# A change to a kernel

A Trainium2 kernel in raw Bass. Each change is traced through the code before it is run; then its result is given, and at the end why.

## The inputs

From the reference program:

~~~python
kernel_name = 'mk_decoder_preln_d1_seqx_r8_9339b6'
~~~

The reference program's inputs, by name, type and shape:

~~~text
x: float32 [16, 256, 128]
ctx_768: float32 [16, 1601, 96]
L0_attn_w_q: float32 [128, 128]
L0_attn_b_q: float32 [128]
L0_attn_w_k: float32 [128, 128]
L0_attn_b_k: float32 [128]
L0_attn_w_v: float32 [128, 128]
L0_attn_b_v: float32 [128]
L0_attn_w_out: float32 [128, 128]
L0_attn_b_out: float32 [128]
L0_xattn_Wq: float32 [128, 1024]
L0_xattn_Wk: float32 [96, 1024]
L0_xattn_Wv: float32 [96, 1024]
L0_xattn_Wo: float32 [1024, 128]
L0_xattn_bo: float32 [128]
L0_ffn_attention_mask: float32 [4, 1, 512, 512]
L0_ffn_position_ids: int32 [4, 512]
L0_ffn_router_w: float32 [128, 1]
L0_ffn_router_b: float32 [1]
L0_ffn_wq: float32 [128, 128]
L0_ffn_wk: float32 [128, 128]
L0_ffn_wv: float32 [128, 128]
L0_ffn_wo: float32 [128, 128]
L0_ffn_w1: float32 [128, 512]
L0_ffn_w2: float32 [512, 128]
L0_ffn_ln1: float32 [128]
L0_ffn_ln2: float32 [128]
~~~

## The kernel

This version passes the check below. Parts that the changes do not touch are left out, as marked.

~~~python
from collections import namedtuple
from contextlib import ExitStack
import numpy as np
import concourse.bass as bass
from concourse import mybir
F32 = mybir.dt.float32
BF16 = mybir.dt.bfloat16
F16 = mybir.dt.float16
I32 = mybir.dt.int32
ALU = mybir.AluOpType
ACT = mybir.ActivationFunctionType
AX_X = mybir.AxisListType.X
AX_XY = mybir.AxisListType.XY
P = 128
B, S, D = 16, 256, 128
T = S // P
NC, DC = 1601, 96
H, DH = 16, 64
KT = 13
KP = -(-NC // KT)
KFULL = NC - (KP - 1) * KT
EVEN_ROWS = KP // 16 * 16
HP = H // 2
QD = 4
MC = H * DC // P
QC = MC // QD
W2 = 2 * S
TILES = HP * KT
TOTAL = B * TILES
LAST_PAIRS = TOTAL // 2 - 4
F = 512
FH, FD = 16, 8
CAP = S // 8
NSEL = CAP - 1
MB, MS = 4, 512
NG = B // 4
LN_EPS, RMS_EPS = 1e-5, 1e-6
ROPE_BASE = 10000.0
PRING = 10
ERING = 12
AV_LAG = 8
ROUND_LAG = 2
LO_LAG = 4
NQ = 4
NKEY = KT * KP // NQ
EARLY = 4
SA_SCALE = float(D) ** -0.5
TURN = (6.28125, 0.00193500518798828125, 3.0199159819560e-07)
MAGIC = 1.5 * 2.0 ** 23
REST = 2.0 ** -6
KEEP = 1.0 - REST
SHIFT = 6
EXPONENT = 0x7F800000
SHIFT_ROW = 4096.0
LEAST = -3.0e38
PI = 3.1415925
Step = namedtuple("Step", "kind a i")
def self_attention(b):
    return [(k, b) for k in ("ln_stats0", "ln0", "sa_t", "sa_qk", "sa_v", "sa_s", "sa_turn", "sa_o",
                             "ln_stats1", "sa_n2", "sa_f")]
def chosen(gq):
    kinds = ((1, "c_gather"), (0, "c_rs1"), (0, "c_ra1"), (1, "c_turn"), (1, "c_qkm"), (0, "c_rope"), (1, "c_val"),
             (1, "c_tqk"), (0, "c_keys"), (1, "c_sc"), (1, "c_texp"), (0, "c_den"), (1, "c_att"), (1, "c_tatt"),
             (1, "c_po"), (0, "c_rs2"), (0, "c_ra2"), (1, "c_thid"), (1, "c_up"), (1, "c_down"))
    return [(u, (k, gq)) for u, k in kinds] + [(1, ("c_scat", gq, b4)) for b4 in range(4)]
SA_PLACES = (5, 8, 10, 12, 30, 32, 56)
SEL_PLACE = 35
TURN_PLACES = (55, 60, 62, 64)
SIGMA_PLACE = 68
CHOSEN_PLACES = (82, 83, 84, 87, 94)
LATER = {
# ... lines 72 to 77 left out
Q_LEAD, MAX_LEAD, ROW_LEAD = 38, 35, 9
FIRST_HEADS = ((2, 4, 0, 6, 8), (4, 8, 7, 19, 20), (8, 12, 20, 40, 43), (12, 16, 43, 66, 69))
def beside_plan():
    at = {}
    for gq in range(NG - 1):
        places = iter([TILES * b + k for b in range(4 * gq + 4, 4 * gq + 8) for k in CHOSEN_PLACES])
        n = 0
        for uses_bank, step in chosen(gq):
            n = next(p for p in places if p > n) if uses_bank else n + 1
            at.setdefault(n // TILES, []).append((n % TILES, step))
    return at
def transposes_of(b):
    return [("ctx_t", b, part, t0, min(t0 + 7, KT)) for part in range(2) for t0 in (0, 7)]
def context_of(b):
    return [(k, b, x) for k in ("ctx_hi", "ctx_lo") for x in range(2)]
def spread(steps, first, last):
    return [(first + k * (last - first + 1) // len(steps), step) for k, step in enumerate(steps)]
def maximum(n, ht):
    return [("diff", n, ht), ("base", n, ht), ("fold", n, ht)]
# ... lines 97 to 113 left out
        after = AV_LAG + KT + 5
# ... lines 115 to 159 left out
    def put(n, kind, *a):
        stream.append((n + shift.get(kind, 0), len(stream), (kind, *a)))
# ... lines 162 to 200 left out
SPARE = {
# ... lines 202 to 209 left out
    def __init__(self, eng):
        self.eng, self.seen = eng, {}
    def wait_ge(self, sem, value):
        if self.seen.get(id(sem), 0) < value:
            self.eng.wait_ge(sem, value)
            self.seen[id(sem)] = value
def build(nc, a, out):
    with ExitStack() as ctx:
        def sb(name, shape, dt=F32, until=ctx):
            return until.enter_context(nc.sbuf_tensor(name, shape, dt))
        sems = {}
        def sg(name):
            if name not in sems:
                sems[name] = ctx.enter_context(nc.semaphore(name))
            return sems[name]
        pe, act, dve, pool, sp = nc.tensor, nc.scalar, nc.vector, nc.gpsimd, nc.sync
        PS = ctx.enter_context(nc.psum_tensor("PS", [P, 8, 512], F32))
# ... lines 227 to 230 left out
        slots = sb("slots", [P, CAP])
        sloti = sb("sloti", [P, CAP], I32)
        headmask = sb("headmask", [P, FH])
# ... lines 234 to 239 left out
        xbo = sb("xbo", [P, P])
# ... lines 241 to 249 left out
        rbc = sb("rbc", [P, 1])
        posi = sb("posi", [P, MB, T], I32)
        msk = sb("msk", [P, MB, T, S])
        X = sb("X", [P, B * T, D])
        XW = D + 1 + FD
        X3 = sb("X3", [P, 4, T, XW])
        GT = sb("GT", [P, 4, T, CAP])
        stats = sb("stats", [P, 3, T, 6])
        mv = sb("mv", [P, 3, T, 2])
        rstd = sb("rstd", [P, 3, T])
        junk = sb("junk", [P, 8, S], BF16)
        cnt = sb("cnt", [P, 2, 3, T])
        wraw = sb("wraw", [P, 2, T])
        keep = sb("keep", [P, 2, T])
        rank = sb("rank", [P, 2, T])
# ... lines 265 to 268 left out
        XS = sb("XS", [P, XW])
# ... lines 270 to 276 left out
        QK = sb("QK", [P, 2, FH, 2, FD // 2])
        QR = sb("QR", [P, 2, FH, 2, FD // 2])
        rt = sb("rt", [P, 2, 2 * FH, FD // 2])
        fqkT = sb("fqkT", [P, 2, P])
        VX = sb("VX", [P, 4, FH // 4, 32])
        KX = sb("KX", [P, 4, FH, CAP])
        SC = sb("SC", [P, FH, CAP])
        fmx = sb("fmx", [P, FH])
        fden = sb("fden", [P, FH])
        ON = sb("ON", [P, FH, FD])
        oT = sb("oT", [P, P])
        XA = sb("XA", [P, D])
# ... lines 289 to 291 left out
        HT = spread_keys[:, 0, :].rearrange("p (f n) -> p f n", n=P)
        eT = spread_keys[:, 1, :].rearrange("p (h q) -> p h q", q=P)
        hn4 = spread_keys[:, 2, :].rearrange("p (b r k) -> p b r k", b=4, r=4)
        GS = spread_keys[:, 3, 0:T * P].rearrange("p (t q) -> p t q", q=P)
        X2T = sb("X2T", [P, 2, 2, S], F16)
        G = sb("G", [P, 2, H, DC], F16)
        M = sb("M", [P, MC, D])
        rden_u = sb("rden_u", [P, 2, 4])
        Cf = sb("Cf", [KP, KT, DC])
# ... lines 301 to 304 left out
        AH = sb("AH", [DC + 1, H * S], F16)
        AL = sb("AL", [DC, H * S], F16)
        KD = [sb(f"KD{i}", [DC, 2 * NKEY], F16) for i in range(2)]
# ... lines 308 to 310 left out
        sigma = sb("sigma", [P, 4])
        u_scale = sb("u_scale", [P, 4])
        gmx = sb("gmx", [P, 2])
        gtop = sb("gtop", [P, 2])
        gscale = sb("gscale", [P, 2])
        gkeep = sb("gkeep", [P, 2])
        gback = sb("gback", [P, 2])
        qscale = sb("qscale", [P, 2, 4, 2])
        U = [sb(f"U{i}", [P, 4, DC + 1]) for i in range(2)]
        Un = [sb(f"Un{i}", [P, T, 4, DC]) for i in range(2)]
        UT = sb("UT", [P, T, QC, P])
        pmax = sb("pmax", [P, 2, H * T])
        mh = sb("mh", [H * T, P], F16)
        xn = sb("xn", [P, T, D])
# ... lines 325 to 340 left out
        wvd = sb("wvd", [P, HP, 320], until=raw)
        raw.close()
        PF = sb("PF", [KP, PRING, W2])
        EH = sb("EH", [KP, ERING, W2], F16)
        EL = sb("EL", [KP, ERING, W2], F16)
        esum = sb("esum", [KP, ERING // 2])
        x_dram = a["x"].rearrange("b (p t) d -> p b t d", t=T)
        out_dram = out.rearrange("b (p t) d -> p b t d", t=T)
        X4 = X[:, :, :].rearrange("p (b t) d -> p b t d", t=T)
        rows = [slice(32 * b4, 32 * b4 + 32) for b4 in range(4)]
        GM_BANKS = ((2, 3, 6, 0), (4, 5, 2, 6))
        HEAD_BANKS = (7, 6, 0, 1)
        TAIL_BANKS = (0, 1, 2, 3, 4, 6, 7)
        LAST_TURN = ("turn_u", B - 1, QD - 1, 1)
        LAST_SUMS = B * HP - 1
        G2 = G[:, :, :, :].rearrange("p w (j e) c -> p w e j c", e=2)
        M_CHUNKS = [of for m in range(HP // 2)
                    for of in (((2 * m, 0),), ((2 * m, P), (2 * m + 1, -64)), ((2 * m + 1, 64),))]
        CONST_IDENT, CONST_TURNS, CONST_ALL = 5, 12, 28
        HALVES = (slice(0, 7), slice(7, KT))
        BUSY = {("sa_t", 0): 9, ("sa_qk", 0): 2, ("sa_o", 0): 1, ("sa_f", 0): 4, ("q", 0, 0): 4, ("diff", 0, 0): 3,
# ... lines 362 to 367 left out
        STREAM_BUSY = {}
        for gq in range(NG - 1):
            STREAM_BUSY |= {("base", 4 * gq + 6, 7): 7, ("c_thid", gq): 11, ("c_scat", gq, 0): 3}
        BUSY_LATER = (("sa_f", 0), ("q", 0, 0), *((k, 0, ht) for k in ("diff", "base") for ht in range(4)))
# ... lines 372 to 378 left out
        M_PLACED = {}
# ... lines 380 to 383 left out
        def rounded(p):
            if p >= LAST_PAIRS:
                return sg("eh_act"), p - LAST_PAIRS + LAST_PAIRS // 4 + 1
            return (sg("eh_act"), p // 4 + 1) if p % 4 == 0 else (sg("eh_dve"), p // 4 * 3 + p % 4)
        def lowered(p):
            return (sg("lo_dve"), p - LAST_PAIRS + 1) if p >= LAST_PAIRS else (sg("lo_pool"), p + 1)
        def bank_of(s):
            k = spare_place[(s.kind, *s.a)]
            if k < head_upto:
                return HEAD_BANKS[k % 4]
            if (s.kind, *s.a) == LAST_TURN:
                return 2
            return 7 if k < tail_from else TAIL_BANKS[(k - tail_from) % 7]
        def left(s):
            return sg(SPARE[s.kind]), s.i * (T if s.kind == "sel_row" else 1)
        def last_of_head(bank):
            return left([s for k, s in enumerate(spare[:head_upto]) if HEAD_BANKS[k % 4] == bank][-1])
        def freed(s):
            k = spare_place[(s.kind, *s.a)]
            if k == head_upto:
                return last_of_head(7)
            if (s.kind, *s.a) == LAST_TURN:
                return sg("relu"), len(fold_of)
            before = k - 4 if k < head_upto else k - 1 if k < tail_from else k - 7
            if before < 0 or tail_from <= k < tail_from + 6:
                return None
            if k == tail_from + 6:
                before = tail_from - 1
            return left(spare[before])
# ... lines 413 to 415 left out
            def bank_free(s):
                k = spare_place[(s.kind, *s.a)]
                if tail_from <= k < tail_from + 6:
                    w.wait_ge(sg("un_last"), 1)
                    w.wait_ge(sg("relu"), len(fold_of))
                    w.wait_ge(sg("fold"), len(fold_of))
                    w.wait_ge(sg("ex"), TOTAL)
                elif freed(s):
                    w.wait_ge(*freed(s))
                return bank_of(s)
            w.wait_ge(sg("const"), CONST_IDENT)
            wide = identb[:, :].rearrange("p (o c) -> p o c", o=1).to_broadcast([P, 4, P])
            def keep_busy(*step):
                bank = 6 if step in BUSY_LATER else 5
                if step in BUSY_LATER:
                    w.wait_ge(*last_of_head(6))
                for _ in range(BUSY.get(step, 0)):
                    pe.matmul(PS[:, bank, :], identb[:, :], wide, start=True, stop=True)
            def keep_busy_until_scores(n, *step):
                w.wait_ge(sg("ex"), n - 1)
                for _ in range(STREAM_BUSY[step]):
                    pe.matmul(PS[:, 4 + n % 2, :], identb[:, :], wide, start=True, stop=True)
# ... lines 438 to 759 left out
        def scalar_program():
# ... lines 761 to 768 left out
            for s in orders["act"]:
# ... lines 770 to 868 left out
                elif k == "sa_f":
                    b, = s.a
                    w.wait_ge(sg("sa_f_mm"), i)
                    act.activation(X2T[:, 0, b % 2, :], PS[:, bank_of(s), 0:S], ACT.Copy,
                                   scale=REST).then_inc(sg("x2_hi"), 1)
                elif k == "gsplit":
                    q, = s.a
                    w.wait_ge(sg("g_scale"), q + 1)
                    for even in range(2):
                        g = PS[:, GM_BANKS[q][even], :].rearrange("p (h c) -> p h c", c=P)[:, :, 0:DC]
                        act.activation(G2[:, 0, even, 4 * q:4 * q + 4, :], g, ACT.Copy,
                                       scale=gkeep[:, q:q + 1]).then_inc(sg("g_hi"), 1)
                elif k == "trig":
                    w.wait_ge(sg("trig_in"), 1)
# ... lines 883 to 899 left out
                elif k == "c_sc":
                    w.wait_ge(sg("c_scs"), i)
                    act.activation(SC[:, :, 0:NSEL], SC[:, :, 0:NSEL], ACT.Exp).then_inc(sg("c_exp"), 1)
                elif k == "c_texp":
                    w.wait_ge(sg("cte_mm"), i)
# ... lines 905 to 920 left out
        def vector_program():
            w = Waits(dve)
            dve.memset(wvd[:, :, :], 0.0).then_inc(sg("wvd_zero"), 1)
            own = 0
            def own_step():
                nonlocal own
                own += 1
                return sg("dve_step"), 1
            def own_steps():
                return sg("dve_step"), own
            def normalize(which, b, dst_of, done):
                w.wait_ge(sg(f"ln_rstd{which}"), b + 1)
                for t in range(T):
                    m = dve.tensor_scalar(dst_of(t), X[:, T * b + t, :], mv[:, which, t, 0:1],
                                          rstd[:, which, t:t + 1], ALU.subtract, ALU.mult)
                m.then_inc(sg(done), 1)
            def scale_queries(b, halves):
                j = b % 4
                w.wait_ge(sg("sigma"), b + 1)
                w.wait_ge(sg("g_scale"), halves.stop)
                dve.tensor_scalar(qscale[:, 0, j, halves], gback[:, halves], u_scale[:, j:j + 1], None, ALU.mult)
                dve.tensor_scalar(qscale[:, 1, j, halves], gback[:, halves], u_scale[:, j:j + 1], KEEP, ALU.mult,
                                  ALU.mult).then_inc(sg("q_scale"), 1)
            for s in orders["dve"]:
                k, i = s.kind, s.i
                if k == "round" and s.a[0] % 4 and s.a[0] < LAST_PAIRS:
                    n = 2 * s.a[0] + 1
                    f, r = n % PRING, n % ERING
                    w.wait_ge(sg("ex"), n + 1)
                    if n >= ERING:
                        w.wait_ge(sg("av"), n - ERING + 1)
                    dve.tensor_scalar(EH[:, r - 1:r + 1, :], PF[:, f - 1:f + 1, :], KEEP, None, ALU.mult, ALU.add,
                                      accum_out=esum[:, r // 2:r // 2 + 1]).then_inc(sg("eh_dve"), 1)
                elif k == "lo" and s.a[0] >= LAST_PAIRS:
                    n = 2 * s.a[0] + 1
# ... lines 956 to 959 left out
                    dve.tensor_tensor(EL[:, r - 1:r + 1, :], PF[:, f - 1:f + 1, :], EH[:, r - 1:r + 1, :],
                                      ALU.subtract).then_inc(sg("lo_dve"), 1)
                elif k == "keys":
                    b, = s.a
# ... lines 964 to 967 left out
                    dve.tensor_tensor(KD[b % 2][:, :], keys[:, 2 * NKEY:4 * NKEY], keys[:, 0:2 * NKEY],
                                      ALU.subtract).then_inc(sg("keys"), 1)
                elif k == "fold":
                    b, ht = s.a
# ... lines 972 to 974 left out
                    dve.tensor_tensor_reduce(out=o, in0=o, in1=PS[:, 0:2, 0:NKEY], scale=1.0, scalar=LEAST, op0=ALU.add,
                                             op1=ALU.max, accum_out=pmax[:, b % 2, ht:ht + 1]).then_inc(sg("fold"), 1)
                elif k == "q":
                    b, hp = s.a
# ... lines 979 to 983 left out
                    dve.scalar_tensor_tensor(out=AL[:, cs], in0=PS[0:DC, bank_of(s), :],
                                             scalar=qscale[0:DC, 0, b % 4, half:half + 1], in1=AH[0:DC, cs],
                                             op0=ALU.mult, op1=ALU.subtract).then_inc(sg("q_lo"), 1)
                elif k == "norm" and s.a[0] == LAST_SUMS:
                    x, = s.a
                    sums = PS[:, 6, 0:4 * (DC + 1)].rearrange("p (q c) -> p q c", c=DC + 1)
                    w.wait_ge(sg("av"), TOTAL)
                    w.wait_ge(sg("un"), x - 1)
                    dve.reciprocal(rden_u[:, x % 2, :], sums[:, :, DC]).then_inc(*own_step())
                    w.wait_ge(*own_steps())
                    w.wait_ge(sg("ut_mm"), T * (B * QD - 2))
# ... lines 995 to 1005 left out
                elif (k, *s.a) == LAST_TURN:
# ... lines 1007 to 1009 left out
                    dve.tensor_scalar(UT[:, t, :, :], PS[:, bank_of(s), 0:QC * P].rearrange("p (c q) -> p c q", q=P),
                                      u_scale[:, b % 4:b % 4 + 1], None, ALU.mult).then_inc(sg("ut_last"), 1)
                elif k == "proj":
                    b, qd = s.a
                    w.wait_ge(sg("pj_mm"), i)
                    w.wait_ge(sg("bo_added"), b + 1)
                    w.wait_ge(sg("pj_x"), i - 1)
                    dve.tensor_tensor(X[:, T * b:T * b + T, :], PS[:, bank_of(s), 0:T * D].rearrange("p (t d) -> p t d", d=D),
                                      X[:, T * b:T * b + T, :], ALU.add).then_inc(sg("pj_x"), 1)
                elif k == "ctx_scale" and s.a[0] == 0:
                    w.wait_ge(sg("sigma"), 1)
                    dve.tensor_scalar(Cf[:, :, :], Cf[:, :, :], sigma[0:KP, 0:1], None,
                                      ALU.mult).then_inc(sg("c_scaled"), 1)
                elif k == "ctx_max":
                    b, = s.a
                    w.wait_ge(sg("in_ctx"), 64 * (b + 1))
                    w.wait_ge(sg("sg_mm"), b)
                    dve.tensor_reduce(cmx[:, :], Cf[:, :, :], AX_XY, ALU.max, apply_absolute_value=True).then_inc(sg("cmx"), 1)
                elif k == "sigma":
                    b, = s.a
                    j = b % 4
                    e, inverse = top[:, j:j + 1], sigma[:, j:j + 1]
                    w.wait_ge(sg("sg_mm"), i)
                    dve.tensor_reduce(e, PS[:, bank_of(s), 0:KP], AX_X, ALU.max).then_inc(sg("sg_max"), 1)
                    w.wait_ge(sg("sg_max"), i)
                    dve.tensor_scalar(e, e, 2.0 ** -60, None, ALU.max).then_inc(*own_step())
                    w.wait_ge(*own_steps())
                    dve.tensor_scalar(e.bitcast(I32), e.bitcast(I32), EXPONENT, None, ALU.bitwise_and).then_inc(*own_step())
                    w.wait_ge(*own_steps())
                    dve.tensor_scalar(inverse.bitcast(I32), e.bitcast(I32), -1.0, float((254 + SHIFT + 6) << 23), ALU.mult,
                                      ALU.add).then_inc(*own_step())
                    w.wait_ge(*own_steps())
                    dve.tensor_scalar(u_scale[:, j:j + 1], top[:, j:j + 1], 2.0 ** -SHIFT, None,
# ... lines 1043 to 1045 left out
                elif k == "ctx_lo":
                    b, x = s.a
                    w.wait_ge(sg("c_hi"), 2 * b + x + 1)
                    if b >= 2:
                        w.wait_ge(sg("av"), (b - 1) * TILES)
                        w.wait_ge(sg("ct_mm"), 4 * (b - 1))
                    dve.scalar_tensor_tensor(out=Cl[b % 2][:, HALVES[x], 0:DC], in0=Ch[b % 2][:, HALVES[x], 0:DC],
                                             scalar=-KEEP / REST, in1=Cf[:, HALVES[x], :], op0=ALU.mult,
                                             op1=ALU.add).then_inc(sg("c_split"), 1)
                elif k in ("ln_stats0", "ln_stats1", "ln_stats2"):
                    b, which = s.a[0], int(k[-1])
                    if which == 0:
                        w.wait_ge(sg(f"in_x{min(b, 2)}"), 16 if b < 2 else 16 * (B - 2))
                        w.wait_ge(sg("xn"), i - 1)
                    elif which == 1:
# ... lines 1061 to 1065 left out
                    for t in range(T):
                        m = dve.bn_stats(stats[:, which, t, :], X[:, T * b + t, :])
                    m.then_inc(*own_step())
                    w.wait_ge(*own_steps())
                    for t in range(T):
                        m = dve.bn_aggr(mv[:, which, t, :], stats[:, which, t, :])
                    m.then_inc(sg(f"ln_mv{which}"), 1)
                elif k == "ln0":
                    b, = s.a
# ... lines 1075 to 1081 left out
                elif k == "sa_v":
# ... lines 1083 to 1085 left out
                    dve.tensor_tensor(vp[:, :, :], PS[:, bank_of(s), 0:T * D].rearrange("p (t d) -> p t d", d=D),
                                      crow[:, :].rearrange("p (o d) -> p o d", o=1).to_broadcast([P, T, D]),
                                      ALU.add).then_inc(sg("sa_vp"), 1)
                elif k == "sa_s":
                    w.wait_ge(sg("sa_s_mm"), i)
# ... lines 1091 to 1093 left out
                elif k == "sa_o":
                    b, = s.a
                    w.wait_ge(sg("sa_ex"), i)
                    dve.reciprocal(rden[:, :], den[:, :]).then_inc(*own_step())
                    w.wait_ge(sg("sa_o_mm"), i)
                    w.wait_ge(*own_steps())
# ... lines 1100 to 1108 left out
                elif k == "sa_f":
                    b, = s.a
                    w.wait_ge(sg("x2_hi"), i)
                    dve.scalar_tensor_tensor(out=X2T[:, 1, b % 2, :], in0=X2T[:, 0, b % 2, :], scalar=-KEEP / REST,
                                             in1=PS[:, bank_of(s), 0:S], op0=ALU.mult,
                                             op1=ALU.add).then_inc(sg("x2_lo"), 1)
                elif k == "bias":
                    b, = s.a
                    w.wait_ge(sg("xn2"), i)
                    w.wait_ge(sg("in_xbo"), 16)
                    dve.tensor_tensor(X[:, T * b:T * b + T, :], X[:, T * b:T * b + T, :],
                                      xbo[:, :].rearrange("p (o d) -> p o d", o=1).to_broadcast([P, T, D]),
                                      ALU.add).then_inc(sg("bo_added"), 1)
                elif k == "wvo":
                    w.wait_ge(sg("wvo_mm"), 1)
                    w.wait_ge(sg("in_wvo"), 64)
                    dve.tensor_copy(wvo[:, :], PS[:, bank_of(s), 0:P])
                    dve.tensor_tensor(crow[:, :], PS[:, bank_of(s), P:2 * P], brow[:, :], ALU.add).then_inc(sg("crow"), 1)
                elif k == "gm":
                    q, part = s.a
# ... lines 1129 to 1141 left out
                elif k == "gtop":
                    q, = s.a
                    e, inverse = gtop[:, q:q + 1], gscale[:, q:q + 1]
                    w.wait_ge(sg("gt_mm"), q + 1)
                    dve.tensor_reduce(e, PS[:, bank_of(s), 0:P], AX_X, ALU.max).then_inc(sg("gt_max"), 1)
                    w.wait_ge(sg("gt_max"), q + 1)
                    dve.tensor_scalar(e, e, 2.0 ** -60, None, ALU.max).then_inc(*own_step())
                    w.wait_ge(*own_steps())
                    dve.tensor_scalar(e.bitcast(I32), e.bitcast(I32), EXPONENT, None, ALU.bitwise_and).then_inc(*own_step())
                    w.wait_ge(*own_steps())
                    dve.tensor_scalar(inverse.bitcast(I32), e.bitcast(I32), -1.0, float((254 + SHIFT + 6) << 23), ALU.mult,
                                      ALU.add).then_inc(*own_step())
                    dve.tensor_scalar(gback[:, q:q + 1], e, 2.0 ** -SHIFT * DH ** -0.5, None, ALU.mult)
                    w.wait_ge(*own_steps())
                    dve.tensor_scalar(gkeep[:, q:q + 1], inverse, KEEP, None, ALU.mult).then_inc(sg("g_scale"), 1)
                elif k == "gsplit":
                    q, = s.a
                    scale_queries(0, slice(q, q + 1))
                    for even in range(2):
# ... lines 1161 to 1163 left out
                        dve.scalar_tensor_tensor(out=G2[:, 1, even, js, :], in0=g, scalar=gscale[:, q:q + 1],
                                                 in1=G2[:, 0, even, js, :], op0=ALU.mult,
                                                 op1=ALU.subtract).then_inc(sg("g_lo"), 1)
                elif k == "trig":
                    n, f = MB * T, FD // 2
                    w.wait_ge(sg("in_pos"), 16)
                    w.wait_ge(sg("const"), CONST_TURNS)
                    dve.tensor_copy(posf[:, :], posi[:, :, :].rearrange("p b t -> p (b t)")).then_inc(*own_step())
                    w.wait_ge(*own_steps())
                    dve.tensor_tensor(ang[:, :, :], posf[:, :].rearrange("p (n o) -> p n o", o=1).to_broadcast([P, n, f]),
                                      inv_freq[:, :].rearrange("p (o f) -> p o f", o=1).to_broadcast([P, n, f]),
                                      ALU.mult).then_inc(*own_step())
                    w.wait_ge(*own_steps())
                    dve.tensor_scalar(turns[:, :, :], ang[:, :, :], float(1 / (2 * np.pi)), MAGIC, ALU.mult,
                                      ALU.add).then_inc(*own_step())
                    w.wait_ge(*own_steps())
                    dve.tensor_scalar(turns[:, :, :], turns[:, :, :], -MAGIC, None, ALU.add).then_inc(*own_step())
                    for j, part in enumerate(TURN):
                        w.wait_ge(*own_steps())
                        dve.scalar_tensor_tensor(out=ang[:, :, :], in0=turns[:, :, :], scalar=-part, in1=ang[:, :, :],
                                                 op0=ALU.mult, op1=ALU.add).then_inc(*own_step())
                    tr = trig[:, :, :, :, :].rearrange("p b t w f -> p (b t) w f")
                    w.wait_ge(*own_steps())
                    dve.tensor_scalar(tr[:, :, 0, :], ang[:, :, :], float(np.pi / 2), None,
                                      ALU.add).then_inc(*own_step())
                    w.wait_ge(*own_steps())
                    dve.tensor_scalar(turns[:, :, :], tr[:, :, 0, :], PI, -2 * np.pi, ALU.is_gt,
                                      ALU.mult).then_inc(*own_step())
                    w.wait_ge(*own_steps())
                    dve.tensor_tensor(tr[:, :, 0, :], tr[:, :, 0, :], turns[:, :, :], ALU.add).then_inc(*own_step())
                    w.wait_ge(*own_steps())
                    dve.tensor_scalar(tr[:, :, 0, :], tr[:, :, 0, :], -PI, PI, ALU.max, ALU.min).then_inc(*own_step())
                    dve.tensor_scalar(tr[:, :, 1, :], ang[:, :, :], -PI, PI, ALU.max, ALU.min).then_inc(sg("trig_in"), 1)
                elif k == "sel_w":
                    b, = s.a
# ... lines 1199 to 1205 left out
                    for t in range(T):
                        m = dve.tensor_tensor_reduce(out=junk[:, 6 + t, 0:D], in0=X3[:, j, t, 0:D], in1=rwr[:, :],
                                                     scale=1.0, scalar=0.0, op0=ALU.mult, op1=ALU.add,
                                                     accum_out=wraw[:, b % 2, t:t + 1])
                    m.then_inc(*own_step())
                    w.wait_ge(*own_steps())
                    dve.tensor_copy(X3[:, j, :, D + 1:XW], trig[:, min(b, MB - 1), :, :, :].rearrange(
                        "p t w f -> p t (w f)"))
                    dve.tensor_scalar(X3[:, j, :, D], wraw[:, b % 2, :], rbc[:, 0:1], None,
                                      ALU.add).then_inc(sg("sel_w"), 1)
                elif k == "sel_count":
                    b, t = s.a
                    j = b % 2
                    row = PS[:, 7, 0:S]
                    w.wait_ge(sg("sel_row"), b + 1)
                    w.wait_ge(sg("const"), CONST_ALL)
# ... lines 1222 to 1225 left out
                    dve.scalar_tensor_tensor(out=junk[:, 4 + t, :], in0=row, scalar=wt,
                                             in1=lower[:, t, :, :].rearrange("p u q -> p (u q)"), op0=ALU.is_equal,
                                             op1=ALU.mult, accum_out=cnt[:, j, 2, t:t + 1]).then_inc(sg("sel_cnt"), 1)
                elif k == "sel_rank":
                    b, = s.a
                    j = b % 2
                    w.wait_ge(sg("sel_cnt"), T * i)
                    dve.tensor_tensor(rank[:, j, :], cnt[:, j, 0, :], cnt[:, j, 2, :], ALU.add)
                    dve.tensor_scalar(keep[:, j, :], cnt[:, j, 1, :], NSEL + 0.5, None,
                                      ALU.is_gt).then_inc(*own_step())
                    w.wait_ge(*own_steps())
                    if b >= 4:
                        w.wait_ge(sg("cq_mm"), b // 4)
                        w.wait_ge(sg("cg_gtt"), b // 4)
                    for t in range(T):
                        m = dve.tensor_scalar(GT[:, b % 4, t, :], slots[:, :], rank[:, j, t:t + 1], None, ALU.is_equal)
                    m.then_inc(sg("sel"), 1)
                    for t in range(T):
                        m = dve.scalar_tensor_tensor(out=X[:, T * b + t, :], in0=X3[:, b % 4, t, 0:D],
                                                     scalar=keep[:, j, t:t + 1], in1=X[:, T * b + t, :],
                                                     op0=ALU.mult, op1=ALU.add)
                    m.then_inc(sg("sel_x"), 1)
                elif k == "c_gather":
                    w.wait_ge(sg("cg_mm"), i)
                    dve.tensor_copy(XS[:, :], PS[:, bank_of(s), 0:XW]).then_inc(sg("cg_xs"), 1)
                elif k in ("c_rs1", "c_rs2"):
                    n = int(k[-1])
                    x = XS[:, 0:D] if n == 1 else XA[:, :]
                    w.wait_ge(sg("cg_xs" if n == 1 else "c_xa"), i)
                    dve.tensor_tensor_reduce(out=sq[:, :], in0=x, in1=x, scale=1.0, scalar=0.0, op0=ALU.mult,
                                             op1=ALU.add, accum_out=ss[:, n - 1:n]).then_inc(sg(f"c_ss{n}"), 1)
                elif k in ("c_ra1", "c_ra2"):
                    n = int(k[-1])
                    x, gain = (XS[:, 0:D], ln1r) if n == 1 else (XA[:, :], ln2r)
                    w.wait_ge(sg(f"c_rms{n}"), i)
                    w.wait_ge(sg("in_rows"), 64)
                    dve.scalar_tensor_tensor(out=hn[:, :], in0=x, scalar=ss[:, n - 1:n], in1=gain[:, :], op0=ALU.mult,
                                             op1=ALU.mult).then_inc(sg(f"c_hn{n}"), 1)
                elif k == "c_turn":
                    w.wait_ge(sg("ctn_mm"), i)
                    w.wait_ge(sg("c_hnT"), i)
                    dve.tensor_copy(mrT[:, :, :], PS[:, bank_of(s), P:(1 + T) * P].rearrange(
                        "p (t q) -> p t q", q=P)).then_inc(sg("c_mrT"), 1)
                elif k == "c_qkm":
                    w.wait_ge(sg("cq_mm"), i)
                    dve.tensor_copy(msel[:, :], PS[:, bank_of(s), 0:CAP]).then_inc(sg("c_msel"), 1)
                elif k == "c_rope":
                    w.wait_ge(sg("c_qk"), i)
                    src = QK[:, :, :, :, :].rearrange("p w h u f -> p (w h) u f")
                    dst = QR[:, :, :, :, :].rearrange("p w h u f -> p (w h) u f")
                    c0 = D + 1
                    co, si = (XS[:, c0 + x * FD // 2:c0 + (x + 1) * FD // 2].rearrange("p (o f) -> p o f", o=1)
                              .to_broadcast([P, 2 * FH, FD // 2]) for x in range(2))
                    dve.tensor_tensor(dst[:, :, 0, :], src[:, :, 0, :], co, ALU.mult)
                    dve.tensor_tensor(dst[:, :, 1, :], src[:, :, 1, :], co, ALU.mult)
                    dve.tensor_tensor(rt[:, 0, :, :], src[:, :, 1, :], si, ALU.mult)
                    dve.tensor_tensor(rt[:, 1, :, :], src[:, :, 0, :], si, ALU.mult).then_inc(*own_step())
                    w.wait_ge(*own_steps())
                    dve.tensor_tensor(dst[:, :, 0, :], dst[:, :, 0, :], rt[:, 0, :, :], ALU.subtract)
                    dve.tensor_tensor(dst[:, :, 1, :], dst[:, :, 1, :], rt[:, 1, :, :], ALU.add).then_inc(sg("c_rope"), 1)
                elif k == "c_val":
                    w.wait_ge(sg("cv_mm"), i)
                    dve.tensor_tensor(VX[:, :, :, :].rearrange("p b h n -> p (b h) n"),
                                      PS[:, bank_of(s), :].rearrange("p (b n) -> p b n", n=32),
                                      blockmask[:, :].rearrange("p (o n) -> p o n", o=1).to_broadcast([P, FH, 32]),
                                      ALU.mult).then_inc(sg("c_vx"), 1)
                elif k == "c_keys":
                    w.wait_ge(sg("c_fqk"), i)
                    for b4 in range(4):
                        dve.tensor_tensor(
                            KX[:, b4, :, :],
                            fqkT[:, 1, rows[b4]].rearrange("p (o k) -> p o k", o=1).to_broadcast([P, FH, CAP]),
                            headmask[:, :].rearrange("p (h o) -> p h o", o=1).to_broadcast([P, FH, CAP]),
                            ALU.mult).then_inc(sg("c_kx"), 1)
                elif k == "c_sc":
                    w.wait_ge(sg("csc_mm"), i)
                    w.wait_ge(sg("const"), CONST_ALL)
                    dve.scalar_tensor_tensor(
                        out=SC[:, :, 0:NSEL],
                        in0=PS[:, bank_of(s), :].rearrange("p (h k) -> p h k", k=CAP)[:, :, 0:NSEL],
                        scalar=float(FD) ** -0.5,
                        in1=msel[:, 0:NSEL].rearrange("p (o k) -> p o k", o=1).to_broadcast([P, FH, NSEL]),
                        op0=ALU.mult, op1=ALU.add).then_inc(sg("c_sc0"), 1)
                    w.wait_ge(sg("c_sc0"), i)
                    dve.tensor_reduce(fmx[:, :], SC[:, :, 0:NSEL], AX_X, ALU.max).then_inc(*own_step())
                    w.wait_ge(*own_steps())
                    dve.tensor_tensor(SC[:, :, 0:NSEL], SC[:, :, 0:NSEL],
                                      fmx[:, :].rearrange("p (h o) -> p h o", o=1).to_broadcast([P, FH, NSEL]),
                                      ALU.subtract).then_inc(sg("c_scs"), 1)
                elif k == "c_den":
                    w.wait_ge(sg("c_exp"), i)
                    dve.tensor_reduce(fden[:, :], SC[:, :, 0:NSEL], AX_X, ALU.add).then_inc(*own_step())
                    w.wait_ge(*own_steps())
                    dve.reciprocal(fden[:, :], fden[:, :]).then_inc(sg("c_den"), 1)
                elif k == "c_att":
# ... lines 1321 to 1325 left out
                elif k == "c_po":
                    w.wait_ge(sg("cpo_mm"), i)
                    dve.tensor_tensor(XA[:, :], PS[:, bank_of(s), 0:D], XS[:, 0:D], ALU.add).then_inc(sg("c_xa"), 1)
                elif k == "c_thid":
                    w.wait_ge(sg("cth_mm"), i)
                    w.wait_ge(sg("c_hn2T"), i)
                    dve.tensor_copy(GS[:, :, :], PS[:, bank_of(s), P:(1 + T) * P].rearrange(
                        "p (t q) -> p t q", q=P)).then_inc(sg("c_gs"), 1)
                elif k == "c_down":
                    w.wait_ge(sg("cd_mm"), i)
                    dve.tensor_tensor(XA[:, :], PS[:, bank_of(s), 0:D], XA[:, :], ALU.add).then_inc(sg("c_x2"), 1)
                    w.wait_ge(sg("c_x2"), i)
                    dve.tensor_scalar(XA[:, :], XA[:, :], XS[:, D:D + 1], None, ALU.mult).then_inc(sg("c_proc"), 1)
                elif k == "c_scat":
                    gq, b4 = s.a
                    b = 4 * gq + b4
                    w.wait_ge(sg("cs_mm"), i)
                    dve.tensor_tensor(X[:, T * b:T * b + T, :], PS[:, bank_of(s), 0:T * D].rearrange(
                        "p (t d) -> p t d", d=D), X[:, T * b:T * b + T, :], ALU.add).then_inc(sg("c_out"), 1)
        def pool_program():
            w = Waits(pool)
            made = 0
            def const(*made_now):
                nonlocal made
                for ins in made_now:
                    made += 1
                    ins.then_inc(sg("const"), 1)
            def const_ready():
                w.wait_ge(sg("const"), made)
            roots = 0
            def rsqrt(dst, var, n, scale, eps, done):
                nonlocal roots
                roots += 1
                pool.tensor_scalar(dst, var, scale, eps, ALU.mult, ALU.add).then_inc(sg("pool_eps"), 1)
                w.wait_ge(sg("pool_eps"), roots)
                pool.tensor_tensor(dst, dst, minus_half[:, 0:n], ALU.pow).then_inc(sg(done), 1)
            for t in (ident, identb):
                const(pool.memset(t[:, :], 0.0))
# ... lines 1364 to 1370 left out
            for s in orders["pool"]:
# ... lines 1372 to 1405 left out
                elif k in ("ln_stats0", "ln_stats1", "ln_stats2"):
                    which = int(k[-1])
                    w.wait_ge(sg(f"ln_mv{which}"), i)
                    rsqrt(rstd[:, which, :], mv[:, which, :, 1], T, 1.0, LN_EPS, f"ln_rstd{which}")
                elif k == "lo" and s.a[0] < LAST_PAIRS:
# ... lines 1411 to 1418 left out
                    pool.tensor_tensor(EL[:, r - 1:r + 1, :], PF[:, f - 1:f + 1, :], EH[:, r - 1:r + 1, :],
                                       ALU.subtract).then_inc(sg("lo_pool"), 1)
                elif k == "norm" and s.a[0] < LAST_SUMS:
                    x, = s.a
# ... lines 1423 to 1446 left out
            def row(name):
                return a[name].rearrange("(o n) -> o n", o=1).to_broadcast([P, a[name].shape[0]])
            def load_x(b):
                sp.dma_start(X4[:, b, :, :], x_dram[:, b, :, :]).then_inc(sg(f"in_x{min(b, 2)}"), 16)
            def load_context(b):
                c, upto = a["ctx_768"], (KP - 1) * KT
                if b >= 1:
                    w.wait_ge(sg("c_split"), 2 * b)
                whole = c[b, 0:upto, :].rearrange("(p t) d -> p t d", t=KT)
                for ps in (slice(0, EVEN_ROWS), slice(EVEN_ROWS, KP - 1)):
                    sp.dma_start(Cf[ps, :, :], whole[ps, :, :]).then_inc(sg("in_ctx"), 16)
                sp.dma_start(Cf[KP - 1:KP, 0:KFULL, :],
                             c[b, upto:NC, :].rearrange("(o t) d -> o t d", o=1)).then_inc(sg("in_ctx"), 16)
                sp.dma_start(Cf[KP - 1:KP, KFULL:KT, :],
                             c[b, NC - (KT - KFULL):NC, :].rearrange("(o t) d -> o t d", o=1)).then_inc(sg("in_ctx"), 16)
# ... lines 1462 to 1518 left out
_NAMES = {
# ... lines 1520 to 1526 left out
_TRANSPOSED = {
# ... lines 1528 to 1530 left out
def kernel(**inputs):
# ... lines 1532 to 1535 left out
    for names, flip in ((_NAMES, False), (_TRANSPOSED, True)):
        for name, source in names.items():
# ... lines 1538 to 1540 left out
            aps[name] = nc.dram_tensor(f"in_{name}", v.shape, mybir.dt.from_np(v.dtype), kind="ExternalInput").ap()
    out = nc.dram_tensor("out_x", (B, S, D), F32, kind="ExternalOutput").ap()
# ... lines 1543 to 1546 left out
~~~

## The check

Each version is built for the chip and then run in the instruction-level simulator with its race detector on. The run must end, and the outputs must be finite and agree with the reference within bounds. A version can fail by a data race, a semaphore race, a deadlock, NaN or inf, wrong values, a read of memory that it has not written, or a refusal by the build. The simulator fills memory that was never written with NaN and refuses most reads of bytes that still belong to an earlier tile. The race detector takes semaphore waits and drains, with what follows from them, as order. Queue order serves between TensorE's matmuls and transposes, except in the row-tile case below; on another engine it does not order a compute instruction's write after an earlier compute instruction's read, whatever the distance. It also counts as data races, when nothing orders them, two engines on one PSUM bank and 32-partition quadrant, reads included; two matmuls from different row tiles of one tiling mode into one bank and quadrant; and two Pool instructions in which different Q7 cores both read or both write the same 16 partitions, the cores being counted from each operand's start partition. A wait on an engine's compute instruction covers its earlier compute instructions. Most reads of SBUF or PSUM bytes last written under another tensor's name are refused, padding included.

## Change 1, to the kernel above

~~~diff
--- before.py
+++ after.py
@@ -53,6 +53,7 @@
 EXPONENT = 0x7F800000
 SHIFT_ROW = 4096.0
 LEAST = -3.0e38
+UNREAD = 32
 PI = 3.1415925
 Step = namedtuple("Step", "kind a i")
 def self_attention(b):
@@ -314,7 +315,7 @@
         gtop = sb("gtop", [P, 2])
         gscale = sb("gscale", [P, 2])
         gkeep = sb("gkeep", [P, 2])
-        gback = sb("gback", [P, 2])
+        gback = sb("gback", [P, 2, 2])
         qscale = sb("qscale", [P, 2, 4, 2])
         U = [sb(f"U{i}", [P, 4, DC + 1]) for i in range(2)]
         Un = [sb(f"Un{i}", [P, T, 4, DC]) for i in range(2)]
@@ -344,6 +345,7 @@
         EH = sb("EH", [KP, ERING, W2], F16)
         EL = sb("EL", [KP, ERING, W2], F16)
         esum = sb("esum", [KP, ERING // 2])
+        unread = sb("unread", [P, UNREAD])
         x_dram = a["x"].rearrange("b (p t) d -> p b t d", t=T)
         out_dram = out.rearrange("b (p t) d -> p b t d", t=T)
         X4 = X[:, :, :].rearrange("p (b t) d -> p b t d", t=T)
@@ -928,19 +930,24 @@
                 return sg("dve_step"), 1
             def own_steps():
                 return sg("dve_step"), own
+            spilled = 0
+            def spill():
+                nonlocal spilled
+                spilled += 1
+                return unread[:, spilled % UNREAD:spilled % UNREAD + 1]
             def normalize(which, b, dst_of, done):
                 w.wait_ge(sg(f"ln_rstd{which}"), b + 1)
                 for t in range(T):
-                    m = dve.tensor_scalar(dst_of(t), X[:, T * b + t, :], mv[:, which, t, 0:1],
-                                          rstd[:, which, t:t + 1], ALU.subtract, ALU.mult)
+                    m = dve.scalar_tensor_tensor(out=dst_of(t), in0=X[:, T * b + t, :], scalar=mv[:, which, t, 0:1],
+                                                 in1=rstd[:, which, t:t + 1].to_broadcast([P, D]), op0=ALU.subtract,
+                                                 op1=ALU.mult, accum_out=spill())
                 m.then_inc(sg(done), 1)
             def scale_queries(b, halves):
                 j = b % 4
                 w.wait_ge(sg("sigma"), b + 1)
                 w.wait_ge(sg("g_scale"), halves.stop)
-                dve.tensor_scalar(qscale[:, 0, j, halves], gback[:, halves], u_scale[:, j:j + 1], None, ALU.mult)
-                dve.tensor_scalar(qscale[:, 1, j, halves], gback[:, halves], u_scale[:, j:j + 1], KEEP, ALU.mult,
-                                  ALU.mult).then_inc(sg("q_scale"), 1)
+                dve.tensor_scalar(qscale[:, :, j, halves], gback[:, :, halves], u_scale[:, j:j + 1], None, ALU.mult, ALU.add,
+                                  accum_out=spill()).then_inc(sg("q_scale"), 1)
             for s in orders["dve"]:
                 k, i = s.kind, s.i
                 if k == "round" and s.a[0] % 4 and s.a[0] < LAST_PAIRS:
@@ -1050,8 +1057,8 @@
                         w.wait_ge(sg("av"), (b - 1) * TILES)
                         w.wait_ge(sg("ct_mm"), 4 * (b - 1))
                     dve.scalar_tensor_tensor(out=Cl[b % 2][:, HALVES[x], 0:DC], in0=Ch[b % 2][:, HALVES[x], 0:DC],
-                                             scalar=-KEEP / REST, in1=Cf[:, HALVES[x], :], op0=ALU.mult,
-                                             op1=ALU.add).then_inc(sg("c_split"), 1)
+                                             scalar=-KEEP / REST, in1=Cf[:, HALVES[x], :], op0=ALU.mult, op1=ALU.add,
+                                             accum_out=spill()[0:KP, :]).then_inc(sg("c_split"), 1)
                 elif k in ("ln_stats0", "ln_stats1", "ln_stats2"):
                     b, which = s.a[0], int(k[-1])
                     if which == 0:
@@ -1116,9 +1123,10 @@
                     b, = s.a
                     w.wait_ge(sg("xn2"), i)
                     w.wait_ge(sg("in_xbo"), 16)
-                    dve.tensor_tensor(X[:, T * b:T * b + T, :], X[:, T * b:T * b + T, :],
-                                      xbo[:, :].rearrange("p (o d) -> p o d", o=1).to_broadcast([P, T, D]),
-                                      ALU.add).then_inc(sg("bo_added"), 1)
+                    dve.tensor_tensor_reduce(out=X[:, T * b:T * b + T, :], in0=X[:, T * b:T * b + T, :],
+                                             in1=xbo[:, :].rearrange("p (o d) -> p o d", o=1).to_broadcast([P, T, D]),
+                                             scale=1.0, scalar=0.0, op0=ALU.add, op1=ALU.add,
+                                             accum_out=spill()).then_inc(sg("bo_added"), 1)
                 elif k == "wvo":
                     w.wait_ge(sg("wvo_mm"), 1)
                     w.wait_ge(sg("in_wvo"), 64)
@@ -1151,7 +1159,8 @@
                     w.wait_ge(*own_steps())
                     dve.tensor_scalar(inverse.bitcast(I32), e.bitcast(I32), -1.0, float((254 + SHIFT + 6) << 23), ALU.mult,
                                       ALU.add).then_inc(*own_step())
-                    dve.tensor_scalar(gback[:, q:q + 1], e, 2.0 ** -SHIFT * DH ** -0.5, None, ALU.mult)
+                    for n, keep_of in enumerate((1.0, KEEP)):
+                        dve.tensor_scalar(gback[:, n, q:q + 1], e, 2.0 ** -SHIFT * DH ** -0.5 * keep_of, None, ALU.mult)
                     w.wait_ge(*own_steps())
                     dve.tensor_scalar(gkeep[:, q:q + 1], inverse, KEEP, None, ALU.mult).then_inc(sg("g_scale"), 1)
                 elif k == "gsplit":
@@ -1211,8 +1220,8 @@
                     w.wait_ge(*own_steps())
                     dve.tensor_copy(X3[:, j, :, D + 1:XW], trig[:, min(b, MB - 1), :, :, :].rearrange(
                         "p t w f -> p t (w f)"))
-                    dve.tensor_scalar(X3[:, j, :, D], wraw[:, b % 2, :], rbc[:, 0:1], None,
-                                      ALU.add).then_inc(sg("sel_w"), 1)
+                    dve.tensor_scalar(X3[:, j, :, D], wraw[:, b % 2, :], rbc[:, 0:1], None, ALU.add, ALU.add,
+                                      accum_out=spill()).then_inc(sg("sel_w"), 1)
                 elif k == "sel_count":
                     b, t = s.a
                     j = b % 2
@@ -1230,7 +1239,8 @@
                     b, = s.a
                     j = b % 2
                     w.wait_ge(sg("sel_cnt"), T * i)
-                    dve.tensor_tensor(rank[:, j, :], cnt[:, j, 0, :], cnt[:, j, 2, :], ALU.add)
+                    dve.tensor_tensor_reduce(out=rank[:, j, :], in0=cnt[:, j, 0, :], in1=cnt[:, j, 2, :], scale=1.0,
+                                             scalar=0.0, op0=ALU.add, op1=ALU.add, accum_out=spill())
                     dve.tensor_scalar(keep[:, j, :], cnt[:, j, 1, :], NSEL + 0.5, None,
                                       ALU.is_gt).then_inc(*own_step())
                     w.wait_ge(*own_steps())
@@ -1238,12 +1248,13 @@
                         w.wait_ge(sg("cq_mm"), b // 4)
                         w.wait_ge(sg("cg_gtt"), b // 4)
                     for t in range(T):
-                        m = dve.tensor_scalar(GT[:, b % 4, t, :], slots[:, :], rank[:, j, t:t + 1], None, ALU.is_equal)
+                        m = dve.tensor_scalar(GT[:, b % 4, t, :], slots[:, :], rank[:, j, t:t + 1], None, ALU.is_equal,
+                                              ALU.add, accum_out=spill())
                     m.then_inc(sg("sel"), 1)
                     for t in range(T):
                         m = dve.scalar_tensor_tensor(out=X[:, T * b + t, :], in0=X3[:, b % 4, t, 0:D],
                                                      scalar=keep[:, j, t:t + 1], in1=X[:, T * b + t, :],
-                                                     op0=ALU.mult, op1=ALU.add)
+                                                     op0=ALU.mult, op1=ALU.add, accum_out=spill())
                     m.then_inc(sg("sel_x"), 1)
                 elif k == "c_gather":
                     w.wait_ge(sg("cg_mm"), i)
@@ -1260,7 +1271,7 @@
                     w.wait_ge(sg(f"c_rms{n}"), i)
                     w.wait_ge(sg("in_rows"), 64)
                     dve.scalar_tensor_tensor(out=hn[:, :], in0=x, scalar=ss[:, n - 1:n], in1=gain[:, :], op0=ALU.mult,
-                                             op1=ALU.mult).then_inc(sg(f"c_hn{n}"), 1)
+                                             op1=ALU.mult, accum_out=spill()).then_inc(sg(f"c_hn{n}"), 1)
                 elif k == "c_turn":
                     w.wait_ge(sg("ctn_mm"), i)
                     w.wait_ge(sg("c_hnT"), i)
@@ -1276,13 +1287,19 @@
                     c0 = D + 1
                     co, si = (XS[:, c0 + x * FD // 2:c0 + (x + 1) * FD // 2].rearrange("p (o f) -> p o f", o=1)
                               .to_broadcast([P, 2 * FH, FD // 2]) for x in range(2))
-                    dve.tensor_tensor(dst[:, :, 0, :], src[:, :, 0, :], co, ALU.mult)
-                    dve.tensor_tensor(dst[:, :, 1, :], src[:, :, 1, :], co, ALU.mult)
-                    dve.tensor_tensor(rt[:, 0, :, :], src[:, :, 1, :], si, ALU.mult)
-                    dve.tensor_tensor(rt[:, 1, :, :], src[:, :, 0, :], si, ALU.mult).then_inc(*own_step())
-                    w.wait_ge(*own_steps())
-                    dve.tensor_tensor(dst[:, :, 0, :], dst[:, :, 0, :], rt[:, 0, :, :], ALU.subtract)
-                    dve.tensor_tensor(dst[:, :, 1, :], dst[:, :, 1, :], rt[:, 1, :, :], ALU.add).then_inc(sg("c_rope"), 1)
+                    for half in range(2):
+                        dve.tensor_tensor_reduce(out=dst[:, :, half, :], in0=src[:, :, half, :], in1=co, scale=1.0, scalar=0.0,
+                                                 op0=ALU.mult, op1=ALU.add, accum_out=spill())
+                    for half in range(2):
+                        m = dve.tensor_tensor_reduce(out=rt[:, half, :, :], in0=src[:, :, 1 - half, :], in1=si, scale=1.0,
+                                                     scalar=0.0, op0=ALU.mult, op1=ALU.add, accum_out=spill())
+                    m.then_inc(*own_step())
+                    w.wait_ge(*own_steps())
+                    dve.tensor_tensor_reduce(out=dst[:, :, 0, :], in0=dst[:, :, 0, :], in1=rt[:, 0, :, :], scale=1.0,
+                                             scalar=LEAST, op0=ALU.subtract, op1=ALU.max, accum_out=spill())
+                    dve.tensor_tensor_reduce(out=dst[:, :, 1, :], in0=dst[:, :, 1, :], in1=rt[:, 1, :, :], scale=1.0,
+                                             scalar=0.0, op0=ALU.add, op1=ALU.add,
+                                             accum_out=spill()).then_inc(sg("c_rope"), 1)
                 elif k == "c_val":
                     w.wait_ge(sg("cv_mm"), i)
                     dve.tensor_tensor(VX[:, :, :, :].rearrange("p b h n -> p (b h) n"),
@@ -1292,11 +1309,12 @@
                 elif k == "c_keys":
                     w.wait_ge(sg("c_fqk"), i)
                     for b4 in range(4):
-                        dve.tensor_tensor(
-                            KX[:, b4, :, :],
-                            fqkT[:, 1, rows[b4]].rearrange("p (o k) -> p o k", o=1).to_broadcast([P, FH, CAP]),
-                            headmask[:, :].rearrange("p (h o) -> p h o", o=1).to_broadcast([P, FH, CAP]),
-                            ALU.mult).then_inc(sg("c_kx"), 1)
+                        dve.tensor_tensor_reduce(
+                            out=KX[:, b4, :, :],
+                            in0=fqkT[:, 1, rows[b4]].rearrange("p (o k) -> p o k", o=1).to_broadcast([P, FH, CAP]),
+                            in1=headmask[:, :].rearrange("p (h o) -> p h o", o=1).to_broadcast([P, FH, CAP]),
+                            scale=1.0, scalar=0.0, op0=ALU.mult, op1=ALU.add,
+                            accum_out=spill()).then_inc(sg("c_kx"), 1)
                 elif k == "c_sc":
                     w.wait_ge(sg("csc_mm"), i)
                     w.wait_ge(sg("const"), CONST_ALL)
@@ -1309,9 +1327,10 @@
                     w.wait_ge(sg("c_sc0"), i)
                     dve.tensor_reduce(fmx[:, :], SC[:, :, 0:NSEL], AX_X, ALU.max).then_inc(*own_step())
                     w.wait_ge(*own_steps())
-                    dve.tensor_tensor(SC[:, :, 0:NSEL], SC[:, :, 0:NSEL],
-                                      fmx[:, :].rearrange("p (h o) -> p h o", o=1).to_broadcast([P, FH, NSEL]),
-                                      ALU.subtract).then_inc(sg("c_scs"), 1)
+                    dve.tensor_tensor_reduce(out=SC[:, :, 0:NSEL], in0=SC[:, :, 0:NSEL],
+                                             in1=fmx[:, :].rearrange("p (h o) -> p h o", o=1).to_broadcast([P, FH, NSEL]),
+                                             scale=1.0, scalar=LEAST, op0=ALU.subtract, op1=ALU.max,
+                                             accum_out=spill()).then_inc(sg("c_scs"), 1)
                 elif k == "c_den":
                     w.wait_ge(sg("c_exp"), i)
                     dve.tensor_reduce(fden[:, :], SC[:, :, 0:NSEL], AX_X, ALU.add).then_inc(*own_step())
@@ -1335,7 +1354,8 @@
                     w.wait_ge(sg("cd_mm"), i)
                     dve.tensor_tensor(XA[:, :], PS[:, bank_of(s), 0:D], XA[:, :], ALU.add).then_inc(sg("c_x2"), 1)
                     w.wait_ge(sg("c_x2"), i)
-                    dve.tensor_scalar(XA[:, :], XA[:, :], XS[:, D:D + 1], None, ALU.mult).then_inc(sg("c_proc"), 1)
+                    dve.tensor_scalar(XA[:, :], XA[:, :], XS[:, D:D + 1], None, ALU.mult, ALU.add,
+                                      accum_out=spill()).then_inc(sg("c_proc"), 1)
                 elif k == "c_scat":
                     gq, b4 = s.a
                     b = 4 * gq + b4
~~~

### Trace

1. Hunks in order.
- `UNREAD = 32`: new constant.
- `gback` grows from `[P, 2]` to `[P, 2, 2]`.
- New SBUF tensor `unread`, `[P, 32]` fp32, allocated after `raw.close()` and `esum`.
- `spill()` hands out column `spilled % 32` of `unread`; `normalize` becomes `scalar_tensor_tensor` with `rstd` broadcast as `in1`; `scale_queries` merges two instructions into one over `qscale[:, :, j, halves]`.
- `ctx_lo`: adds `accum_out=spill()[0:KP, :]`.
- `bias`: becomes `tensor_tensor_reduce` in place on `X`.
- `gtop`: two writes, `gback[:, n, q]`.
- `sel_w`, `sel_rank` (`rank`, `GT`, `X`), `c_ra1/2` (`hn`): accumulator outputs.
- `c_rope`: six reduce forms on `QR`, `rt`.
- `c_keys` (`KX`), `c_sc` (`SC`), `c_down` (`XA`): accumulator outputs.
- No semaphore, PSUM bank or wait line changes, except that `q_scale` now sits on the merged instruction and `own_step` on `m`.

2. Space. `unread` costs 32 × 4 = 128 bytes per partition and `gback` grows by 8 bytes. The allocations are partly left out, so no total can be formed.

3. `gback` shape. The printed readers are in `scale_queries` only. For `slice(0, 1)`: `gback[:, :, 0:1]` is `[P, 2, 1]` and `qscale[:, :, 0, 0:1]` is `[P, 2, 1]`. For a slice of both halves both are `[P, 2, 2]`. The writer covers n = 0, 1 for each q. Row 0 keeps the old constant; row 1 carries `KEEP`, so `qscale[:, 1]` is `e * 2^-6 * DH^-0.5 * KEEP * u_scale`. `e` is masked to a power of two, `DH ** -0.5` is 1/8 and `KEEP` is 63/64, so the moved factor is exact.

4. Ordering of `gback`. Both writes precede `dve.tensor_scalar(gkeep[:, q:q + 1], ...).then_inc(sg("g_scale"), 1)`, and the reader has `w.wait_ge(sg("g_scale"), halves.stop)`. A wait on an engine's compute instruction covers its earlier compute instructions, so both rows are complete. Both writes read `e` after the wait that follows the `bitwise_and`. Each q writes its own column once. This closes.

5. Does `ALU.add` with a `None` second scalar alter the main output? In `sel_w`, `GT`, `c_down` and `scale_queries` the form is `tensor_scalar(out, in, s, None, op0, ALU.add, accum_out=...)`. With no second scalar, `op1` has nothing to add to each element; the `round` step shows the form naming the accumulation with `KEEP, None, ALU.mult, ALU.add`, and there `EH` must come out as `PF * KEEP`. What differs from `round` is a pointer first scalar, which the Trainium skill, "DVE: scalar operands, raw-bit mode, write accounting and state across instructions", allows as a `[P, 1]` operand. All new accumulator outputs are fp32, so its int32 restriction is not met.

6. Reduce forms. With `scale=1.0`, `out` is `op0(in0, in1)`, and `scalar` pairs with `op1`: 0.0 for add, `LEAST` for max. `fold` too passes `scalar=LEAST` with `op1=ALU.max`, so `scalar` is likely a seed of the reduction and not part of `out`. In `c_rope`, half 0 gives `rt[:, 0] = src[:, :, 1] * si` and half 1 gives `rt[:, 1] = src[:, :, 0] * si`, matching the removed lines. `m.then_inc(*own_step())` is on the fourth instruction and the wait precedes the two combines. `normalize` gives `(X - mean) * rstd` as before. In the `scalar_tensor_tensor` forms `op1` stays the elementwise operation. Whether the builder accepts broadcast or three-dimensional operands on the subtract/max pair, the Trainium skill does not say.

7. Partitions. `KP = ceil(1601 / 13) = 124`, and `spill()[0:KP, :]` matches `Cl`'s partitions. All other users span 128 partitions. Every SBUF input starts at partition 0; `rows[b4]` in `fqkT[:, 1, rows[b4]]` slices the free dimension. The warning of "VectorE: DVE Perf Modes" in the Trainium skill about two SBUF inputs starting in different quadrants does not apply. The destination `dst_of` of `normalize` is left out.

8. Reads of `unread`. No printed line reads it. It may reuse bytes freed by `raw.close()`, such as `wvd`. A write under a new name is not a refused read, but it must follow the last reader of the old tensor. The address and those readers are left out, so this stays undecided. Its first write comes at the first `ln0`, early in the kernel, which makes it a real exposure: if the freed range is smaller than `PF`, `EH`, `EL` together, `unread` lies beyond it. Those take 10 × 512 × 4 + 2 × 12 × 512 × 2 = 20480 + 24576 = 45056 bytes; `wvd` alone is 8 × 320 × 4 = 10240 bytes, and the rest of `raw` lies in left-out lines.

9. Write after write on `unread`. Write n and write n + 32 hit the same column. Queue order on VectorE is not taken as order here, so a vector-engine wait has to cover write n before write n + 32 issues. Spills per step: `normalize` 2, `scale_queries` 1, `ctx_lo` 1, `bias` 1, `sel_w` 1, `sel_rank` 1 + 2 + 2 = 5, `c_ra` 1, `c_rope` 6, `c_keys` 4, `c_sc` 1, `c_down` 1. Per sample: three normalizations (6), `ctx_lo` twice (2), `bias`, `scale_queries`, `sel_w` (3), `sel_rank` (5) make 16. Per group of four samples `chosen` adds 2 + 6 + 4 + 1 + 1 = 14.

10. Waits between reuses. With 16 spills per sample, 32 spills span about two samples, or one `chosen` group plus a sample. Each `ln_stats` step has `m.then_inc(*own_step())` followed by `w.wait_ge(*own_steps())`, which covers every earlier vector instruction; `sigma`, `sel_w`, `sel_rank`, `c_rope`, `c_sc` and `c_den` do likewise, and `c_down` waits on `c_x2`. `own` rises each time, so `Waits` never drops these. Columns run 1, 2, …, 31, 0, then 1 again at spill 33.

11. Longest run without an own wait. Inside `chosen`, after the wait in `c_rope` come 2 + 4 spills, then `c_sc` waits on `c_sc0`. After the wait in `sel_rank` come 4 spills. Adding every step lacking its own wait once (`ctx_lo` twice, `bias`, `c_ra`, `normalize` thrice, `scale_queries`) gives 2 + 1 + 2 + 6 + 1 = 12 more, still under 32. Each `normalize` needs `ln_rstd`, made from an `ln_stats` step, and `mv` has one slot per `which`, so normalizations cannot bunch without waits between. The last group in the tail runs the same steps with the same waits. The step order itself is left out.

12. Non-finite values. The accumulator of `c_sc` takes a max of `SC - fmx`, at most 0, finite if `msel` is finite. The add accumulators sum finite outputs; `qscale` sums two to four values. None feeds a result.

13. Weighing. No printed line shows a certain fault. Possible ones, in order of being met: a build refusal of an accumulator form (steps 5, 6), then an overlap of `unread` with freed `raw` bytes (step 8), then column reuse. The riskiest new access is the reused write into `unread`, closed by the repeated `w.wait_ge(*own_steps())` that falls within any 32 spills. The version is expected to pass.

Verdict before the run: it passes the check (chance of passing: 72 in 100).

### Result

The version passed the check. It also gave the right result on a Trainium2 chip.

## Why change 1 passed

A near version failed with a data race:

~~~text
RaceCondition: Single-core race (core 0)
WRITE(unread) without proper synchronization with prior op WRITE(unread) which is DVE instruction #6, but this WRITE is only synchronized with DVE instructions through #5.
[cut]
~~~

From that version to this one (the hunks that bear on the fault; 11 others are left out):

~~~diff
--- before.py
+++ after.py
@@ -54,4 +54,5 @@
 SHIFT_ROW = 4096.0
 LEAST = -3.0e38
+UNREAD = 32
 PI = 3.1415925
 Step = namedtuple("Step", "kind a i")
@@ -345,5 +346,5 @@
         EL = sb("EL", [KP, ERING, W2], F16)
         esum = sb("esum", [KP, ERING // 2])
-        unread = sb("unread", [P, 1])
+        unread = sb("unread", [P, UNREAD])
         x_dram = a["x"].rearrange("b (p t) d -> p b t d", t=T)
         out_dram = out.rearrange("b (p t) d -> p b t d", t=T)
@@ -930,4 +931,9 @@
             def own_steps():
                 return sg("dve_step"), own
+            spilled = 0
+            def spill():
+                nonlocal spilled
+                spilled += 1
+                return unread[:, spilled % UNREAD:spilled % UNREAD + 1]
             def normalize(which, b, dst_of, done):
                 w.wait_ge(sg(f"ln_rstd{which}"), b + 1)
@@ -935,5 +941,5 @@
                     m = dve.scalar_tensor_tensor(out=dst_of(t), in0=X[:, T * b + t, :], scalar=mv[:, which, t, 0:1],
                                                  in1=rstd[:, which, t:t + 1].to_broadcast([P, D]), op0=ALU.subtract,
-                                                 op1=ALU.mult, accum_out=unread[:, :])
+                                                 op1=ALU.mult, accum_out=spill())
                 m.then_inc(sg(done), 1)
             def scale_queries(b, halves):
~~~

The change sends many discarded VectorE accumulator results into `unread`, and two writes to the same bytes are the easiest break. The near version has `unread = sb("unread", [P, 1])` and `accum_out=unread[:, :]` in `normalize`, the one use that is printed. In `normalize`, `for t in range(T)` issues two such instructions with no wait between them, and only the second carries `m.then_inc(sg(done), 1)`. The message reports a write to `unread` unordered with the write by DVE instruction #6, being synchronized only through #5. It does not name source lines; the pair is likely the two instructions of the first `normalize`. The deciding rule, which the message bears out: a VectorE write after a VectorE write to the same bytes needs a wait or an explicit drain, and queue order does not serve.

The passing version keeps those instructions but `spill()` returns `unread[:, spilled % UNREAD:spilled % UNREAD + 1]`, so neighbours write different columns and a column returns only after 32 calls. By then a wait on a later VectorE instruction has passed, such as `w.wait_ge(*own_steps())` in `ln_stats`, `sigma`, `sel_w`, `sel_rank` or `c_rope`, and it covers all earlier ones. A sample makes about 16 calls and has several such waits.

No printed line reads `unread`, so the near version's race would likely not alter the output on a chip (not run).

The trace in hindsight. Steps 9 to 11 decided it: column reuse after 32 calls, closed by `w.wait_ge(*own_steps())`. The counts recompute: 5 in `sel_rank`, 14 per `chosen` group, 45056 and 10240 bytes, `KP` 124. The 16 per sample assumes three `normalize` calls and one `scale_queries`, whose call sites are mostly left out; step 11 rests on the left-out step order. The result settles the builder's acceptance of the accumulator forms (steps 5, 6), the space (step 2) and the overlap with freed `raw` bytes (step 8). It shows finite outputs. The chip run confirms the values.

To carry over. When a change adds `accum_out` scratch destinations to VectorE instructions in raw Bass, treat the unread scratch as a real write. Count the calls until a column is reused, and find between the two writes an explicit drain or a wait that covers the first one, such as a wait on it or on a later VectorE compute instruction.
